# A change to a kernel

A Trainium2 kernel in raw Bass. Each change is traced through the code before it is run; then its result is given, and at the end why.

## The inputs

From the reference program:

~~~python
kernel_name = 'mk_dlrm_tower_d1_rec_r8_a6b819'
~~~

The reference program's inputs, by name, type and shape:

~~~text
dense_ctx: float32 [1024, 16]
ids: int32 [1024, 32]
tbl_0: float32 [1000, 32]
tbl_1: float32 [12500, 32]
tbl_2: float32 [1000, 32]
tbl_3: float32 [1000, 32]
tbl_4: float32 [12500, 32]
tbl_5: float32 [1000, 32]
tbl_6: float32 [12500, 32]
tbl_7: float32 [12500, 32]
tbl_8: float32 [12500, 32]
tbl_9: float32 [12500, 32]
tbl_10: float32 [1250, 32]
tbl_11: float32 [1000, 32]
tbl_12: float32 [125000, 32]
tbl_13: float32 [1250, 32]
tbl_14: float32 [125000, 32]
tbl_15: float32 [1000, 32]
tbl_16: float32 [125000, 32]
tbl_17: float32 [1250, 32]
tbl_18: float32 [1250, 32]
tbl_19: float32 [1000, 32]
tbl_20: float32 [1250, 32]
tbl_21: float32 [1250, 32]
tbl_22: float32 [1250, 32]
tbl_23: float32 [12500, 32]
tbl_24: float32 [1250, 32]
tbl_25: float32 [1250, 32]
tbl_26: float32 [125000, 32]
tbl_27: float32 [125000, 32]
tbl_28: float32 [1000, 32]
tbl_29: float32 [1000, 32]
tbl_30: float32 [1000, 32]
tbl_31: float32 [12500, 32]
W_top1: float32 [272, 512]
b_top1: float32 [512]
W_top2: float32 [512, 256]
b_top2: float32 [256]
W_top3: float32 [256, 1]
L0_rec_filter_0: float32 [1, 1024, 128]
L0_rec_filter_1: float32 [1, 4096, 128]
~~~

## The kernel

This version passes the check below. Parts that the changes do not touch are left out, as marked.

~~~python
import concourse.bass as bass
from concourse import mybir
from contextlib import ExitStack
F32 = mybir.dt.float32
F32R = mybir.dt.float32r
I32 = mybir.dt.int32
ALU = mybir.AluOpType
ACT = mybir.ActivationFunctionType
B, F, D = 1024, 32, 32
N = 128
P = 128
BT = B // P
DG = 4
TPB = D // DG
T = BT * TPB
C = DG * P
CHUNKS = 4
HG = C // N
GROUPS = F // HG
HALF = GROUPS // 2
A_BANKS, D_BANKS = 2, 3
FIRST_BANK = 2
PAIRS = DG * HALF
Z0_AT, HI0_AT, LO0_AT = 14, 0, 0
Z_AT, HI_AT, LO_AT = (1, 4, 7), (3, 6, 9), (3, 6, 9)
L1_AT = {3: (0,), 5: (1,), 8: (2,), 11: (3, 4)}
P_AT, P_LO_AT, SUM1_AT, BASE_AT, SUM2_AT = 12, 12, 13, 13, 10
FOUR = 4
SQUARES_TILE, SQUARES_AT = FOUR - 2, 15
FOLD1_AT, FOLD2_AT = (2, 5), (2, 5)
TURN_TILE, TURN_AT, TURN_OUT_AT = TPB - 3, (0, 11), (1, 12)
KEEP_AT = (2, 5, 8, 10)
GATHERED_FIRST = 46
EARLY = 22
ROLLED_BY_ACT = ((0, 0), (0, 4))
ROLLED_BY_DVE = ((0, 1), (0, 2), (0, 3), (1, 0), (1, 1), (1, 2), (1, 3), (1, 4))
POOL_OPS = 3 * DG + 2
SPLIT_HIGH_AT = {(T - 6, 14): (0,), (T - 5, 14): (1,), (T - 4, 14): (2,), (T - 3, 14): (3,), (T - 2, 14): (4, 5),
                 (T - 2, 15): (6,), (T - 1, 0): (7,), (T - 1, 2): (8,), (T - 1, 3): (9,), (T - 1, 5): (10,),
                 (T - 1, 7): (11,)}
SPLIT_LOW_AT = {(T - 6, 15): (0,), (T - 5, 15): (1,), (T - 4, 15): (2,), (T - 3, 15): (3,), (T - 1, 1): (4,),
                (T - 1, 6): (5,), (T - 1, 9): (6,)}
SPLIT_LOW_NEEDS = (1, 2, 3, 4, 7, 11, 12)
WEIGHTS_WITH = T - 5
FEATURES2_AT = 12
H1, H2, DENSE = 512, 256, 16
TOWER_STEPS = H1 // P + H2 // P + 1
HALF_B = 512
def build_cin_tower(nc, dense_t, ids, tables, w0_pairs, w0_swapped, w0_last, w1, wt1, bt1, wt2, bt2, wt3, out):
    ctx = ExitStack()
    with ctx:
        def sb(name, shape, dt=F32):
            return ctx.enter_context(nc.sbuf_tensor(name, shape, dt))
        def sem(name):
            return ctx.enter_context(nc.semaphore(name))
        x_rows = nc.dram_tensor("x_rows", (F + F // 2, T * C), F32, kind="Internal").ap()
        w1h = sb("w1h", [P, F, N], F32R)
# ... lines 58 to 67 left out
        x_four = sb("x_four", [FOUR * F, C])
        sq_hi = sb("sq_hi", [FOUR * F, C], F32R)
        sq_lo = sb("sq_lo", [FOUR * F, C], F32R)
# ... lines 71 to 80 left out
        sum1 = sb("sum1", [P, 2 * C])
        zeros = sb("zeros", [P, C])
        sum2 = sb("sum2", [P, DG * N])
        fold1 = sb("fold1", [P, C // 2])
        fold2 = sb("fold2", [P, DG * N // 2])
        feat1 = sb("feat1", [P, BT, P])
        feat2_rows = sb("feat2_rows", [P, BT, N])
# ... lines 88 to 95 left out
        flat = "p a b -> p (a b)"
# ... lines 97 to 113 left out
        d_bank = [ctx.enter_context(nc.psum_tensor(f"d_bank{i}", [P, HG, N], F32)) for i in range(D_BANKS)]
        a_bank = [ctx.enter_context(nc.psum_tensor(f"a_bank{i}", [P, HG, N], F32)) for i in range(A_BANKS)]
        l1_bank = ctx.enter_context(nc.psum_tensor("l1_bank", [P, C], F32))
        x_bank = ctx.enter_context(nc.psum_tensor("x_bank", [P, C], F32))
        z_bank = ctx.enter_context(nc.psum_tensor("z_bank", [P, C], F32))
        whole_banks = [*(bank_[:, :, :].rearrange(flat) for bank_ in (*d_bank, *a_bank)),
                       l1_bank[:, :], x_bank[:, :], z_bank[:, :]]
        first_turn = (z_bank[:, :], l1_bank[:, :])
        early = [bank_[:, :, :].rearrange(flat) for bank_ in (a_bank[0], d_bank[0], a_bank[1], d_bank[1])]
        spread_bank = (early, [x_bank[:, :], *early[1:]])
        tower_bank = (early[2], z_bank[:, :], x_bank[:, :], early[0])
        def product_place(t, k):
            if t == 0:
                return spread_bank[0][k]
            if t == 1:
                return xb[:, 1, k + 1, :]
            return x_bank[:, :] if k == CHUNKS - 1 else z_bank[:, :]
        def rolled(t, c):
            return xb[:, t, c, :] if c else rolled_base[:, t, :]
        def roll_part(t, c, fields):
            first = 0 if c == 0 else CHUNKS * (c - 1) + 1
            rows = landing[0][:, first + fields.start:first + fields.stop, DG * t:DG * (t + 1)]
            part, field, d_step = (list(step) for step in rows.ap)
            return (rolled(t, c).rearrange("p (j q f) -> p q f j", q=4, f=F)[:, :, fields, :],
                    bass.AP(rows.tensor, rows.offset, [part, [field[0] if c else 0, 4], field, d_step]))
        def early_fields(c):
            if c == 0:
                return (slice(0, EARLY),)
            first = CHUNKS * (c - 1) + 1
            return slice(0, EARLY - first - 3), slice(F - first, F)
        def late_fields(c):
            if c == 0:
                return slice(EARLY, F)
            first = CHUNKS * (c - 1) + 1
            return slice(EARLY - first - 3, F - first)
# ... lines 149 to 172 left out
        base_in_sbuf = sem("base_in_sbuf")
        turned = sem("turned")
        turned_out = sem("turned_out")
        e_ready = sem("e_ready")
        base_in_psum = sem("base_in_psum")
        z_ready = sem("z_ready")
        z_hi_ready = sem("z_hi_ready")
        z_lo_ready = sem("z_lo_ready")
        squared = sem("squared")
        stack_ready = sem("stack_ready")
        four_squared = sem("four_squared")
        four_split = sem("four_split")
# ... lines 185 to 187 left out
        p_lo_ready = sem("p_lo_ready")
        d_done = sem("d_done")
        a_done = sem("a_done")
        sum1_cleared = sem("sum1_cleared")
        sum1_added = sem("sum1_added")
        d_added = sem("d_added")
        a_scaled = sem("a_scaled")
        pool_summed = sem("pool_summed")
        combined = sem("combined")
        rows_folded = sem("rows_folded")
        cols_folded = sem("cols_folded")
# ... lines 199 to 206 left out
        def wait(eng, semaphore, value):
            if value > 0:
                eng.wait_ge(semaphore, value)
        def group_no(t, at):
            return PAIRS * t + at
        def a_no(t, at):
            return group_no(t, at) % A_BANKS
        def d_no(t, at):
            return (group_no(t, at) + FIRST_BANK) % D_BANKS
        def pool_steps(t, k):
            return POOL_OPS * t + k
        def all_gathered(b):
            return 16 * (F * (b // 2 + 1) - (0 if b % 2 else EARLY))
        def turns_in(t):
            return t % TPB == TURN_TILE and t // TPB + 1 < BT
        def squares_in(t):
            if t == 0:
                return 0
            return (t + 2) // FOUR if t % FOUR == SQUARES_TILE and t + 2 < T else None
        def kept(t):
            return len(KEEP_AT) * t // TPB + 1
        def loads_of(t):
            return 80 * (t // 2)
# ... lines 230 to 248 left out
            def rolls(first, copies, rows_apart, t):
                cols = x_rows[first:first + F, bass.ds(t * C, C)]
                whole = cols.ap if isinstance(cols.ap, list) else list(cols.ap)
                row, col = list(whole[0]), list(whole[1])
                return bass.AP(cols.tensor, cols.offset, [[rows_apart * row[0], copies], row, col])
# ... lines 254 to 319 left out
            def add(out_, in0, in1):
                nc.gpsimd.tensor_tensor(out_, in0, in1, ALU.add).then_inc(pool_summed, 1)
            def tile(t):
                for j in range(DG):
                    ring = HALF * (j % 2)
                    at = 3 * j
                    for half in range(2):
                        pool.wait_ge(d_added, group_no(t, HALF * j + 2 * half + 2))
                        if half == 0:
                            wait(pool, pool_summed, pool_steps(t, at))
                        add(pair[:, half, :], mixed[:, ring + 2 * half, :], mixed[:, ring + 2 * half + 1, :])
                    pool.wait_ge(pool_summed, pool_steps(t, at + 2))
                    add(a_sum[:, j, :], pair[:, 0, :], pair[:, 1, :])
                    if GATHERED_FIRST + DG * t + j < BT * F:
                        gather(GATHERED_FIRST + DG * t + j)
                pool.wait_ge(pool_summed, pool_steps(t, 3 * DG))
                add(a_sum[:, :, 0:2 * N], a_sum[:, :, 0:2 * N], a_sum[:, :, 2 * N:4 * N])
                pool.wait_ge(pool_summed, pool_steps(t, 3 * DG + 1))
                wait(pool, combined, t - 1)
                add(a_part[:, t % 2, :, :], a_sum[:, :, 0:N], a_sum[:, :, N:2 * N])
# ... lines 340 to 344 left out
        def _(act):
# ... lines 346 to 355 left out
            def turn_out(b, half, turn):
                wait(act, x_rows_out, 128 * b)
                act.wait_ge(turned, 2 * b + half + 1)
                nc.scalar.activation(x_t[:, half * DG:(half + 1) * DG, :].rearrange("p g b -> p (g b)"),
                                     turn, ACT.Copy).then_inc(turned_out, 1)
            def keep_scalars(b, piece):
                act.wait_ge(gathered[b % 2], all_gathered(b))
                pieces = len(KEEP_AT)
                tiles, rows = TPB // pieces, D // pieces
                at = (b % 2) * TPB + piece * tiles
                ring = e_ring[:, at:at + tiles, :].rearrange("p g (j f) -> p (g j) f", f=F)
                nc.scalar.activation(ring, landing[b % 2][:, 0:F, piece * rows:(piece + 1) * rows].rearrange(
                    "p f d -> p d f"), ACT.Copy).then_inc(e_ready, 1)
            def layer1_out(t):
                act.wait_ge(l1_done, t + 1)
                nc.scalar.activation(p_hi[:, t % 2, :], l1_bank[:, :], ACT.Relu).then_inc(p_ready, 1)
            def base(t):
                act.wait_ge(loaded[t % 2], loads_of(t))
                act.wait_ge(z_lo_ready, CHUNKS * t)
                if turns_in(t - 2):
                    act.wait_ge(turned_out, 2 * ((t - 2) // TPB + 2))
                nc.scalar.activation(x_bank[:, :], xb[:, t % 2, 0, :], ACT.Copy).then_inc(base_in_psum, 1)
            def high_part(t, k):
                act.wait_ge(z_ready, CHUNKS * t + k + 1)
                wait(act, l1_done, t)
                nc.scalar.activation(z_hi[:, k, :], product_place(t, k), ACT.Copy).then_inc(z_hi_ready, 1)
            def square_four(n, t):
                act.wait_ge(four_in, 16 * (n + 1))
                act.wait_ge(sum1_added, t + 1 if t == 0 else t + 2)
                nc.scalar.activation(l1_bank[:, :], x_four[:, :], ACT.Square).then_inc(four_squared, 1)
                if n > 0:
                    act.wait_ge(stacked[0], 48 * (FOUR * n // 2 - 1))
                    act.wait_ge(stacked[1], 48 * (FOUR * n // 2))
                nc.scalar.activation(sq_hi[:, :], x_four[:, :], ACT.Square).then_inc(four_squared, 1)
            def square_first(step):
                if step == 0:
                    act.wait_ge(base_in_sbuf, 1)
                    nc.scalar.activation(x_bank[F:2 * F, :], xb[F:2 * F, 0, 0, :], ACT.Square).then_inc(squared, 1)
                else:
                    nc.scalar.activation(z_stack[:, 0, :], xb[0:3 * F, 0, 0, :], ACT.Square).then_inc(squared, 1)
            def relu_layer2(t):
                act.wait_ge(pool_summed, pool_steps(t, POOL_OPS))
                act.wait_ge(z_lo_ready, CHUNKS * (t + 3) - 1 if t + 2 < T else CHUNKS * T)
                nc.scalar.activation(z_bank[:, :], a_part[:, t % 2, :, :].rearrange(flat), ACT.Relu).then_inc(relued, 1)
            def tile(t):
                act.wait_ge(e_ready, kept(t))
                for at in range(PAIRS):
                    j, g, n = at // HALF, at % HALF, group_no(t, at)
                    act.wait_ge(a_done, n + 1)
                    wait(act, d_added, n + 1 - 2 * HALF)
                    for h in range(HG):
                        field = j * F + 2 * HG * g + h
                        last = nc.scalar.activation(scaled[:, at % (2 * HALF), h * N:(h + 1) * N],
                                                    a_bank[a_no(t, at)][:, h, :], ACT.Copy,
                                                    scale=e_ring[:, t % (2 * TPB), field:field + 1])
                    last.then_inc(a_scaled, 1)
                    if t == 0 and at in KEEP_AT[1:]:
                        keep_scalars(0, KEEP_AT.index(at))
                    if turns_in(t) and at == TURN_OUT_AT[0]:
                        turn_out(t // TPB + 1, 0, l1_bank[:, :])
                    if turns_in(t) and at == TURN_OUT_AT[1]:
                        turn_out(t // TPB + 1, 1, x_bank[:, :])
                    if t // TPB + 1 < BT and t % TPB == TURN_TILE + 1 and at in KEEP_AT:
                        keep_scalars(t // TPB + 1, KEEP_AT.index(at))
                    if t + 1 < T:
                        if at == HI0_AT and t > 0:
                            high_part(t + 1, 0)
                        if at in HI_AT:
                            high_part(t + 1, HI_AT.index(at) + 1)
                        if at == P_AT:
                            layer1_out(t + 1)
                    if at == SUM2_AT and t > 0:
                        relu_layer2(t - 1)
                    if t + 2 < T and at == BASE_AT:
                        base(t + 2)
                    if squares_in(t) is not None and at == (1 if t == 0 else SQUARES_AT):
                        square_four(squares_in(t), t)
                    for k in SPLIT_HIGH_AT.get((t, at), ()):
                        split_high(k)
                    if t + 1 == T and at == FEATURES2_AT - 2:
                        features2_high(0)
            def split_high(k):
                if k == 0:
                    act.wait_ge(tower_in, 6 * 16)
                if k > 4:
                    act.wait_ge(tower_hi, k)
                if k == 7:
                    act.wait_ge(l1_done, T)
                if k == 9:
                    act.wait_ge(dense_in, 16)
                if k == 11:
                    act.wait_ge(cols_folded, BT)
                dst, src = (
                    (wt1h[:, 0, :], wt1_sb[:, 0, :]),
                    (wt1h[:, 1, :], wt1_sb[:, 1, :]),
                    (wt2h[:, 0:2, :], wt2_sb[:, 0:2, :]),
                    (wt2h[:, 2:4, :], wt2_sb[:, 2:4, :]),
                    (wd_stack[:, :], zeros[0:3 * F, :]),
                    (wd_stack[0:DENSE, :], wt1_dense),
                    (wd_stack[F:F + DENSE, :], wt1_dense),
                    (z_stack[:, 0, :], zeros[0:3 * F, :]),
                    (z_stack[:, 1, :], zeros[0:3 * F, :]),
                    (dense_stack[0:DENSE, :], dense_sb),
                    (dense_stack[2 * F:2 * F + DENSE, :], dense_sb),
                    (feat1h[:, 0:HALF_B], feat1_cols[:, 0:HALF_B]))[k]
                nc.scalar.activation(dst, src, ACT.Copy).then_inc(tower_hi, 1)
            def features2_high(half):
                act.wait_ge(rows_turned, half + 1)
                nc.scalar.activation(feat2h[:, half * HALF_B:(half + 1) * HALF_B], l1_bank[:, :],
                                     ACT.Copy).then_inc(feat_hi, 1)
            def base_out(t, from_bank):
                act.wait_ge(spread, t * (CHUNKS + 1) + 1)
                nc.scalar.activation(xb[:, t, 0, :], from_bank, ACT.Copy).then_inc(base_in_sbuf, 1)
            def roll_early(t, c):
                for fields in early_fields(c):
                    to, of = roll_part(t, c, fields)
                    nc.scalar.activation(to, of, ACT.Copy).then_inc(rolled_early, 1)
            def roll(t, c):
                to, of = roll_part(t, c, late_fields(c))
                nc.scalar.activation(to, of, ACT.Copy).then_inc(rolled_act, 1)
# ... lines 476 to 484 left out
            for t, c in ROLLED_BY_ACT:
                roll(t, c)
            base_out(0, x_bank[:, :])
            turn_out(0, 1, first_turn[1])
            high_part(0, 0)
            for step in range(2):
                square_first(step)
            for k in range(1, CHUNKS):
                high_part(0, k)
            keep_scalars(0, 0)
            layer1_out(0)
            base_out(1, z_bank[:, :])
            high_part(1, 0)
            for t in range(T):
                tile(t)
# ... lines 500 to 526 left out
        def _(dve):
# ... lines 528 to 537 left out
            nc.vector.tensor_tensor(w0_stack[2 * F:3 * F, :], w0c, w0_stack[0:F, :].bitcast(F32),
                                    ALU.subtract).then_inc(w0_ready, 1)
            nc.vector.memset(zeros[:, :], 0.0)
            for half in range(2):
                nc.vector.memset(sum1[:, half * C:(half + 1) * C], 0.0).then_inc(sum1_cleared, 1)
            for k, bank_ in enumerate(whole_banks):
                fields = slice(HG * k, HG * (k + 1))
                dve.wait_ge(w1_hi_ready, k + 1)
# ... lines 546 to 549 left out
            def products(t, k):
                if t < 2:
                    dve.wait_ge(base_in_sbuf, t + 1)
                    dve.wait_ge(spread, t * (CHUNKS + 1) + k + 2)
                    one, other = spread_bank[t][k], xb[:, t, 0, :]
                else:
                    dve.wait_ge(base_in_psum, t - 1)
                    one, other = x_bank[:, :], xb[:, t % 2, k + 1, :]
                    if k == CHUNKS - 1:
                        dve.wait_ge(z_ready, CHUNKS * t + k)
                    else:
                        dve.wait_ge(z_lo_ready, CHUNKS * t + k if k else CHUNKS * (t - 1) + CHUNKS - 1)
                        if k == 0:
                            wait(dve, combined, t - 2)
                nc.vector.tensor_tensor(product_place(t, k), one, other, ALU.mult).then_inc(z_ready, 1)
            def low_product(t, k):
                dve.wait_ge(z_hi_ready, CHUNKS * t + k + 1)
                nc.vector.tensor_tensor(z_lo[:, k, :], product_place(t, k), z_hi[:, k, :].bitcast(F32),
                                        ALU.subtract).then_inc(z_lo_ready, 1)
            def stack_low_first():
                dve.wait_ge(squared, 2)
                nc.vector.tensor_tensor(z_stack[F:2 * F, 0, :], x_bank[F:2 * F, :],
                                        z_stack[F:2 * F, 0, :].bitcast(F32),
                                        ALU.subtract).then_inc(stack_ready, 1)
            def low_four(n):
                dve.wait_ge(four_squared, 2 * (n + 1))
                nc.vector.tensor_tensor(sq_lo[:, :], l1_bank[:, :], sq_hi[:, :].bitcast(F32),
                                        ALU.subtract).then_inc(four_split, 1)
            def low_part(t):
                dve.wait_ge(p_ready, t + 1)
                nc.vector.scalar_tensor_tensor(out=p_lo[:, t % 2, :], in0=l1_bank[:, :], scalar=0.0,
                                               in1=p_hi[:, t % 2, :].bitcast(F32), op0=ALU.max,
                                               op1=ALU.subtract).then_inc(p_lo_ready, 1)
            def sum_layer1(t):
                wait(dve, sum1_added, t)
                dve.wait_ge(sum1_cleared, t // TPB + 1)
                at = (t // TPB % 2) * C
                new = sum1[:, at:at + C]
                nc.vector.scalar_tensor_tensor(out=new, in0=l1_bank[:, :], scalar=0.0, in1=new,
                                               op0=ALU.max, op1=ALU.add).then_inc(sum1_added, 1)
            def fold_layer1(b, step):
                at = (b & 1) * C
                if step == 0:
                    dve.wait_ge(sum1_added, TPB * (b + 1))
                    nc.vector.tensor_tensor(fold1[:, :], sum1[:, bass.ds(at, C // 2)],
                                            sum1[:, bass.ds(at + C // 2, C // 2)], ALU.add).then_inc(cols_folded, 1)
                else:
                    dve.wait_ge(cols_folded, 2 * b + 1)
                    nc.vector.tensor_tensor(feat1[:, bass.ds(b, 1), :].rearrange(flat), fold1[:, 0:P],
                                            fold1[:, P:2 * P], ALU.add).then_inc(cols_folded, 1)
                    nc.vector.tensor_copy(sum1[:, bass.ds(at, C)], zeros[:, :]).then_inc(sum1_cleared, 1)
            def sum_layer2(t):
                if t + 1 < T:
                    dve.wait_ge(relued, t + 1)
                    new = z_bank[:, :]
                else:
                    dve.wait_ge(pool_summed, pool_steps(t, POOL_OPS))
                    new = a_part[:, t % 2, :, :].rearrange(flat)
                if t % TPB == 0:
                    nc.vector.tensor_scalar(sum2[:, :], new, 0.0, None, ALU.max).then_inc(combined, 1)
                else:
                    wait(dve, combined, t)
                    nc.vector.scalar_tensor_tensor(out=sum2[:, :], in0=new, scalar=0.0, in1=sum2[:, :],
                                                   op0=ALU.max, op1=ALU.add).then_inc(combined, 1)
            def fold_layer2(b, step):
                if step == 0:
                    dve.wait_ge(combined, TPB * (b + 1))
                    nc.vector.tensor_tensor(fold2[:, :], sum2[:, 0:2 * N], sum2[:, 2 * N:4 * N],
                                            ALU.add).then_inc(rows_folded, 1)
                else:
                    dve.wait_ge(rows_folded, 2 * b + 1)
                    nc.vector.tensor_tensor(feat2_rows[:, bass.ds(b, 1), :].rearrange(flat), fold2[:, 0:N],
                                            fold2[:, N:2 * N], ALU.add).then_inc(rows_folded, 1)
            def tile(t):
                dve.wait_ge(e_ready, kept(t))
                for at in range(PAIRS):
                    j, g, n = at // HALF, at % HALF, group_no(t, at)
                    slot = at % (2 * HALF)
                    if g == 0:
                        wait(dve, pool_summed, pool_steps(t, 3 * j - 4) if j >= 2 else
                             pool_steps(t - 1, 3 * j + 8) if t > 0 else 0)
                    dve.wait_ge(d_done, n + 1)
                    dve.wait_ge(a_scaled, n + 1)
                    for h in range(HG):
                        field = j * F + 2 * HG * g + HG + h
                        cols = slice(h * N, (h + 1) * N)
                        last = nc.vector.scalar_tensor_tensor(
                            out=mixed[:, slot, cols], in0=d_bank[d_no(t, at)][:, h, :],
                            scalar=e_ring[:, t % (2 * TPB), field:field + 1], in1=scaled[:, slot, cols],
                            op0=ALU.mult, op1=ALU.add)
                    last.then_inc(d_added, 1)
                    if t + 1 < T:
                        if at == LO0_AT:
                            low_product(t + 1, 0)
                        if at in Z_AT and t > 0:
                            products(t + 1, Z_AT.index(at) + 1)
                        if at in LO_AT:
                            low_product(t + 1, LO_AT.index(at) + 1)
                        if at == P_LO_AT:
                            low_part(t + 1)
                        if at == SUM1_AT:
                            sum_layer1(t + 1)
                    if t + 2 < T and at == Z0_AT:
                        products(t + 2, 0)
                    if squares_in(t) is not None and at == (2 if t == 0 else SQUARES_AT):
                        low_four(squares_in(t))
                    for k in SPLIT_LOW_AT.get((t, at), ()):
                        split_low(k)
                    if t + 1 == T and at == FEATURES2_AT:
                        features_low(0, 2)
                    if at == SUM2_AT and t > 0:
                        sum_layer2(t - 1)
                    if t > TPB and t % TPB == 1 and at in FOLD2_AT:
                        fold_layer2(t // TPB - 1, FOLD2_AT.index(at))
                    if t > TPB and t % TPB == 2 and at in FOLD1_AT:
                        fold_layer1(t // TPB - 1, FOLD1_AT.index(at))
            def split_low(k):
                dve.wait_ge(tower_hi, SPLIT_LOW_NEEDS[k])
                dst, full, high = (
                    (wt1l[:, 0, :], wt1_sb[:, 0, :], wt1h[:, 0, :]),
                    (wt1l[:, 1, :], wt1_sb[:, 1, :], wt1h[:, 1, :]),
                    (wt2l[:, 0:2, :], wt2_sb[:, 0:2, :], wt2h[:, 0:2, :]),
                    (wt2l[:, 2:4, :], wt2_sb[:, 2:4, :], wt2h[:, 2:4, :]),
                    (wd_stack[2 * F:2 * F + DENSE, :], wt1_dense, wd_stack[0:DENSE, :]),
                    (dense_stack[F:F + DENSE, :], dense_sb, dense_stack[0:DENSE, :]),
                    (feat1l[:, 0:HALF_B], feat1_cols[:, 0:HALF_B], feat1h[:, 0:HALF_B]))[k]
                nc.vector.tensor_tensor(dst, full, high.bitcast(F32), ALU.subtract).then_inc(tower_lo, 1)
            def features_low(half, layer):
                cols = slice(half * HALF_B, (half + 1) * HALF_B)
                dve.wait_ge(feat_hi, 1 if half == 0 else 1 + layer)
                dst, full, high = ((feat1l[:, cols], feat1_cols[:, cols], feat1h[:, cols]) if layer == 1 else
                                   (feat2l[:, cols], l1_bank[:, :], feat2h[:, cols]))
                nc.vector.tensor_tensor(dst, full, high.bitcast(F32), ALU.subtract).then_inc(feat_lo, 1)
# ... lines 683 to 690 left out
            for t, c in ROLLED_BY_DVE:
                to, of = roll_part(t, c, late_fields(c))
                nc.vector.tensor_copy(to, of).then_inc(rolled_dve, 1)
            for k in range(CHUNKS):
                products(0, k)
            for k in range(CHUNKS):
                low_product(0, k)
            stack_low_first()
            low_part(0)
            sum_layer1(0)
            for k in range(CHUNKS):
                products(1, k)
            for t in range(T):
# ... lines 704 to 713 left out
        def _(pe):
            def transposes(b, half, turn):
                for k in range(4):
                    f = 4 * (half * 4 + k)
                    last = nc.tensor.transpose(turn[:, k * P:(k + 1) * P],
                                               landing[b % 2][:, f:f + 4, :].rearrange("p f d -> p (f d)"),
                                               ident[:, :])
                last.then_inc(turned, 1)
            def spread_fields(t, c, bank_):
                turns = rolled(t, c)
                if (t, c) in ROLLED_BY_ACT:
                    pe.wait_ge(rolled_act, ROLLED_BY_ACT.index((t, c)) + 1)
                else:
                    pe.wait_ge(rolled_dve, ROLLED_BY_DVE.index((t, c)) + 1)
                for j in range(DG):
                    last = nc.tensor.transpose(bank_[:, j * P:(j + 1) * P], turns[:, j * P:(j + 1) * P], ident[:, :])
                last.then_inc(spread, 1)
            def layer1(t, k):
                if k == 0:
                    wait(pe, sum1_added, t)
                    if t == 0:
                        pe.wait_ge(turned_out, 2)
                    elif turns_in(t - 1):
                        pe.wait_ge(turned_out, 2 * ((t - 1) // TPB + 1) + 1)
                    if t > 0:
                        pe.wait_ge(four_split, t // FOUR + 1)
                if k < CHUNKS:
                    pe.wait_ge(z_lo_ready, CHUNKS * t + k + 1)
                    nc.tensor.matmul(l1_bank[:, :], w0h[:, k, :], z_hi[:, k, :], start=k == 0, stop=False)
                    nc.tensor.matmul(l1_bank[:, :], w0l[:, k, :], z_hi[:, k, :], start=False, stop=False)
                    nc.tensor.matmul(l1_bank[:, :], w0h[:, k, :], z_lo[:, k, :], start=False, stop=False)
                else:
                    if t == 0:
                        pe.wait_ge(stack_ready, 1)
                    else:
                        pe.wait_ge(stacked[t % 2], 48 * ((t + 1) // 2))
                    nc.tensor.matmul(l1_bank[:, :], w0_stack[:, :], z_stack[:, t % 2, :], start=False,
                                     stop=True).then_inc(l1_done, 1)
            def group(bank_, j, h, par):
                cols = slice(j * P, (j + 1) * P)
                o = bank_[:, :, :].rearrange(flat)
                hi = w1h[:, h:h + HG, :].rearrange("p a b -> p (a b)")
                lo = w1l[:, h:h + HG, :].rearrange("p a b -> p (a b)")
                nc.tensor.matmul(o, p_hi[:, par, cols], hi, start=True, stop=False)
                nc.tensor.matmul(o, p_hi[:, par, cols], lo, start=False, stop=False)
                return nc.tensor.matmul(o, p_lo[:, par, cols], hi, start=False, stop=True)
            def turn_features(half):
                pe.wait_ge(rows_folded, (half + 1) * BT)
                wait(pe, feat_lo, half)
                for k in range(DG):
                    last = nc.tensor.transpose(l1_bank[:, k * P:(k + 1) * P], feat2_rows[:, half * DG + k, :],
                                               ident[:, :])
                last.then_inc(rows_turned, 1)
            def tile(t):
                pe.wait_ge(p_ready, t + 1)
                pe.wait_ge(p_lo_ready, t + 1)
                for at in range(PAIRS):
                    j, g, n = at // HALF, at % HALF, group_no(t, at)
                    wait(pe, a_scaled, n + 1 - A_BANKS)
                    if n == 1:
                        pe.wait_ge(z_ready, CHUNKS + 3)
                    group(a_bank[a_no(t, at)], j, 2 * HG * g, t % 2).then_inc(a_done, 1)
                    wait(pe, d_added, n + 1 - D_BANKS)
                    if n in (1, 2):
                        pe.wait_ge(z_ready, CHUNKS + 2 * n)
                    group(d_bank[d_no(t, at)], j, 2 * HG * g + HG, t % 2).then_inc(d_done, 1)
                    if t + 1 == T and at == 1:
                        pe.wait_ge(sum1_added, T)
                        turn_features(0)
                    if turns_in(t):
                        b = t // TPB + 1
                        if at == TURN_AT[0]:
                            pe.wait_ge(gathered[b % 2], all_gathered(b))
                            pe.wait_ge(sum1_added, t + 1)
                            transposes(b, 0, l1_bank[:, :])
                    if t + 1 < T:
                        for k in L1_AT.get(at, ()):
                            layer1(t + 1, k)
                    if turns_in(t) and at == TURN_AT[1]:
                        pe.wait_ge(z_lo_ready, CHUNKS * (t + 2))
                        transposes(t // TPB + 1, 1, x_bank[:, :])
            pe.wait_ge(ident_made, 2)
            pe.wait_ge(w1_ready, len(whole_banks))
            pe.wait_ge(gathered_early, 16 * EARLY)
            transposes(0, 0, first_turn[0])
            pe.wait_ge(rolled_early, 2 * sum(len(early_fields(c)) for c in range(CHUNKS + 1)))
            spread_fields(0, 0, x_bank[:, :])
            for k in range(CHUNKS):
                spread_fields(0, k + 1, spread_bank[0][k])
            pe.wait_ge(gathered[0], all_gathered(0))
            transposes(0, 1, first_turn[1])
            pe.wait_ge(w0_ready, 1)
            for k in range(CHUNKS + 1):
                layer1(0, k)
            spread_fields(1, 0, z_bank[:, :])
            for k in range(CHUNKS):
                spread_fields(1, k + 1, spread_bank[1][k])
            for t in range(T):
                tile(t)
            pe.wait_ge(combined, T - 1)
            step = 0
            def bank_of(step, rows):
                wait(pe, tower_out, step - 4)
                if step == 3:
                    pe.wait_ge(a_scaled, PAIRS * T)
                return tower_bank[step % 4][0:rows, :]
# ... lines 820 to 852 left out
def kernel(**inputs):
# ... lines 854 to 860 left out
    def chunked(rows):
        return np.ascontiguousarray(w0[rows.ravel()].reshape(CHUNKS, P, N).transpose(1, 0, 2))
# ... lines 863 to 875 left out
    def declare(name, a):
        return nc.dram_tensor(f"in_{name}", a.shape, mybir.dt.from_np(a.dtype), kind="ExternalInput").ap()
    args = {name: declare(name, a) for name, a in arrays.items()}
    args["tables"] = [declare(name, a) for name, a in tables.items()]
    args["out"] = nc.dram_tensor("out_y", (B, 1), F32, kind="ExternalOutput").ap()
# ... lines 881 to 885 left out
~~~

## The check

Each version is built for the chip and then run in the instruction-level simulator with its race detector on. The run must end, and the outputs must be finite and agree with the reference within bounds. A version can fail by a data race, a semaphore race, a deadlock, NaN or inf, wrong values, a read of memory that it has not written, or a refusal by the build. The simulator fills memory that was never written with NaN and refuses most reads of bytes that still belong to an earlier tile. The race detector takes semaphore waits and drains, with what follows from them, as order. Queue order serves between TensorE's matmuls and transposes, except in the row-tile case below; on another engine it does not order a compute instruction's write after an earlier compute instruction's read, whatever the distance. It also counts as data races, when nothing orders them, two engines on one PSUM bank and 32-partition quadrant, reads included; two matmuls from different row tiles of one tiling mode into one bank and quadrant; and two Pool instructions in which different Q7 cores both read or both write the same 16 partitions, the cores being counted from each operand's start partition. A wait on an engine's compute instruction covers its earlier compute instructions. Most reads of SBUF or PSUM bytes last written under another tensor's name are refused, padding included.

## Change 1, to the kernel above

~~~diff
--- before.py
+++ after.py
@@ -21,28 +21,29 @@
 A_BANKS, D_BANKS = 2, 3
 FIRST_BANK = 2
 PAIRS = DG * HALF
-Z0_AT, HI0_AT, LO0_AT = 14, 0, 0
-Z_AT, HI_AT, LO_AT = (1, 4, 7), (3, 6, 9), (3, 6, 9)
-L1_AT = {3: (0,), 5: (1,), 8: (2,), 11: (3, 4)}
-P_AT, P_LO_AT, SUM1_AT, BASE_AT, SUM2_AT = 12, 12, 13, 13, 10
+Z0_AT, HI0_AT, LO0_AT = 13, 15, 15
+Z_AT, HI_AT, LO_AT = (0, 3, 6), (2, 5, 8), (2, 5, 8)
+L1_AT = {4: (0,), 6: (1,), 9: (2,), 11: (3, 4)}
+P_AT, P_LO_AT, SUM1_AT, BASE_AT, SUM2_AT = 12, 12, 1, 13, 11
 FOUR = 4
-SQUARES_TILE, SQUARES_AT = FOUR - 2, 15
-FOLD1_AT, FOLD2_AT = (2, 5), (2, 5)
-TURN_TILE, TURN_AT, TURN_OUT_AT = TPB - 3, (0, 11), (1, 12)
-KEEP_AT = (2, 5, 8, 10)
+SQUARES_TILE, SQUARES_AT, FIRST_SQUARES_AT = FOUR - 2, 7, 3
+FOLD_AT, FOLD2_TILE, FOLD1_TILE = (7, 9), 1, 3
+TURN_TILE, TURN_AT, TURN_OUT_AT = TPB - 3, (8, 11), (10, 12)
+KEEP_AT = (1, 4, 9, 10)
 GATHERED_FIRST = 46
 EARLY = 22
+WARM_MATMULS = 10
 ROLLED_BY_ACT = ((0, 0), (0, 4))
 ROLLED_BY_DVE = ((0, 1), (0, 2), (0, 3), (1, 0), (1, 1), (1, 2), (1, 3), (1, 4))
 POOL_OPS = 3 * DG + 2
 SPLIT_HIGH_AT = {(T - 6, 14): (0,), (T - 5, 14): (1,), (T - 4, 14): (2,), (T - 3, 14): (3,), (T - 2, 14): (4, 5),
                  (T - 2, 15): (6,), (T - 1, 0): (7,), (T - 1, 2): (8,), (T - 1, 3): (9,), (T - 1, 5): (10,),
                  (T - 1, 7): (11,)}
-SPLIT_LOW_AT = {(T - 6, 15): (0,), (T - 5, 15): (1,), (T - 4, 15): (2,), (T - 3, 15): (3,), (T - 1, 1): (4,),
+SPLIT_LOW_AT = {(T - 5, 4): (0,), (T - 4, 4): (1,), (T - 3, 4): (2,), (T - 2, 4): (3,), (T - 1, 1): (4,),
                 (T - 1, 6): (5,), (T - 1, 9): (6,)}
 SPLIT_LOW_NEEDS = (1, 2, 3, 4, 7, 11, 12)
 WEIGHTS_WITH = T - 5
-FEATURES2_AT = 12
+FEATURES2_AT, TURN_FEATURES_AT = 12, 4
 H1, H2, DENSE = 512, 256, 16
 TOWER_STEPS = H1 // P + H2 // P + 1
 HALF_B = 512
@@ -118,9 +119,9 @@
         z_bank = ctx.enter_context(nc.psum_tensor("z_bank", [P, C], F32))
         whole_banks = [*(bank_[:, :, :].rearrange(flat) for bank_ in (*d_bank, *a_bank)),
                        l1_bank[:, :], x_bank[:, :], z_bank[:, :]]
-        first_turn = (z_bank[:, :], l1_bank[:, :])
+        first_turn = (z_bank[:, :], d_bank[FIRST_BANK][:, :, :].rearrange(flat))
         early = [bank_[:, :, :].rearrange(flat) for bank_ in (a_bank[0], d_bank[0], a_bank[1], d_bank[1])]
-        spread_bank = (early, [x_bank[:, :], *early[1:]])
+        spread_bank = (early, [*early[1:], x_bank[:, :]])
         tower_bank = (early[2], z_bank[:, :], x_bank[:, :], early[0])
         def product_place(t, k):
             if t == 0:
@@ -188,7 +189,7 @@
         p_lo_ready = sem("p_lo_ready")
         d_done = sem("d_done")
         a_done = sem("a_done")
-        sum1_cleared = sem("sum1_cleared")
+        fold_staged = sem("fold_staged")
         sum1_added = sem("sum1_added")
         d_added = sem("d_added")
         a_scaled = sem("a_scaled")
@@ -217,6 +218,14 @@
             return POOL_OPS * t + k
         def all_gathered(b):
             return 16 * (F * (b // 2 + 1) - (0 if b % 2 else EARLY))
+        def folds_in(t):
+            if t > TPB and t % TPB == FOLD2_TILE:
+                return t // TPB - 1, 2
+            if t > TPB and t % TPB == FOLD1_TILE:
+                return t // TPB - 1, 1
+            return None
+        def fold_no(b, layer, step):
+            return 4 * b + (0 if layer == 2 else 2) + step + 1
         def turns_in(t):
             return t % TPB == TURN_TILE and t // TPB + 1 < BT
         def squares_in(t):
@@ -381,12 +390,29 @@
                 nc.scalar.activation(z_hi[:, k, :], product_place(t, k), ACT.Copy).then_inc(z_hi_ready, 1)
             def square_four(n, t):
                 act.wait_ge(four_in, 16 * (n + 1))
-                act.wait_ge(sum1_added, t + 1 if t == 0 else t + 2)
-                nc.scalar.activation(l1_bank[:, :], x_four[:, :], ACT.Square).then_inc(four_squared, 1)
+                if t == 0:
+                    act.wait_ge(base_in_sbuf, 2)
+                else:
+                    act.wait_ge(z_lo_ready, CHUNKS * (t + 2) - 1)
+                nc.scalar.activation(z_bank[:, :], x_four[:, :], ACT.Square).then_inc(four_squared, 1)
                 if n > 0:
                     act.wait_ge(stacked[0], 48 * (FOUR * n // 2 - 1))
                     act.wait_ge(stacked[1], 48 * (FOUR * n // 2))
                 nc.scalar.activation(sq_hi[:, :], x_four[:, :], ACT.Square).then_inc(four_squared, 1)
+            def stage_fold(t, step):
+                b, layer = folds_in(t)
+                if step == 0:
+                    act.wait_ge(z_lo_ready, CHUNKS * (t + 2) - 1)
+                if layer == 2:
+                    act.wait_ge(combined, TPB * (b + 1))
+                    wait(act, rows_folded, 2 * b + step)
+                    src = (sum2[:, 0:2 * N], fold2[:, 0:N])[step]
+                else:
+                    act.wait_ge(sum1_added, TPB * (b + 1))
+                    wait(act, cols_folded, 2 * b + step)
+                    at = (b % 2) * C
+                    src = (sum1[:, at:at + C // 2], fold1[:, 0:P])[step]
+                nc.scalar.activation(z_bank[:, 0:(2 * N, N)[step]], src, ACT.Copy).then_inc(fold_staged, 1)
             def square_first(step):
                 if step == 0:
                     act.wait_ge(base_in_sbuf, 1)
@@ -396,6 +422,13 @@
             def relu_layer2(t):
                 act.wait_ge(pool_summed, pool_steps(t, POOL_OPS))
                 act.wait_ge(z_lo_ready, CHUNKS * (t + 3) - 1 if t + 2 < T else CHUNKS * T)
+                if squares_in(t + 1) is not None:
+                    act.wait_ge(four_split, squares_in(t + 1) + 1)
+                if folds_in(t + 1) is not None:
+                    b, layer = folds_in(t + 1)
+                    act.wait_ge(rows_folded if layer == 2 else cols_folded, 2 * b + 2)
+                if turns_in(t + 1):
+                    act.wait_ge(turned_out, 2 * ((t + 1) // TPB + 1) + 1)
                 nc.scalar.activation(z_bank[:, :], a_part[:, t % 2, :, :].rearrange(flat), ACT.Relu).then_inc(relued, 1)
             def tile(t):
                 act.wait_ge(e_ready, kept(t))
@@ -412,23 +445,26 @@
                     if t == 0 and at in KEEP_AT[1:]:
                         keep_scalars(0, KEEP_AT.index(at))
                     if turns_in(t) and at == TURN_OUT_AT[0]:
-                        turn_out(t // TPB + 1, 0, l1_bank[:, :])
-                    if turns_in(t) and at == TURN_OUT_AT[1]:
-                        turn_out(t // TPB + 1, 1, x_bank[:, :])
+                        turn_out(t // TPB + 1, 0, z_bank[:, :])
+                    if folds_in(t) is not None and at in FOLD_AT:
+                        stage_fold(t, FOLD_AT.index(at))
                     if t // TPB + 1 < BT and t % TPB == TURN_TILE + 1 and at in KEEP_AT:
                         keep_scalars(t // TPB + 1, KEEP_AT.index(at))
                     if t + 1 < T:
-                        if at == HI0_AT and t > 0:
-                            high_part(t + 1, 0)
                         if at in HI_AT:
                             high_part(t + 1, HI_AT.index(at) + 1)
                         if at == P_AT:
                             layer1_out(t + 1)
                     if at == SUM2_AT and t > 0:
                         relu_layer2(t - 1)
-                    if t + 2 < T and at == BASE_AT:
-                        base(t + 2)
-                    if squares_in(t) is not None and at == (1 if t == 0 else SQUARES_AT):
+                    if turns_in(t) and at == TURN_OUT_AT[1]:
+                        turn_out(t // TPB + 1, 1, x_bank[:, :])
+                    if t + 2 < T:
+                        if at == BASE_AT:
+                            base(t + 2)
+                        if at == HI0_AT:
+                            high_part(t + 2, 0)
+                    if squares_in(t) is not None and at == (FIRST_SQUARES_AT if t == 0 else SQUARES_AT):
                         square_four(squares_in(t), t)
                     for k in SPLIT_HIGH_AT.get((t, at), ()):
                         split_high(k)
@@ -485,15 +521,16 @@
             for t, c in ROLLED_BY_ACT:
                 roll(t, c)
             base_out(0, x_bank[:, :])
+            high_part(0, 0)
+            high_part(0, 1)
+            square_first(0)
+            high_part(0, 2)
+            high_part(0, 3)
+            square_first(1)
+            base_out(1, z_bank[:, :])
             turn_out(0, 1, first_turn[1])
-            high_part(0, 0)
-            for step in range(2):
-                square_first(step)
-            for k in range(1, CHUNKS):
-                high_part(0, k)
             keep_scalars(0, 0)
             layer1_out(0)
-            base_out(1, z_bank[:, :])
             high_part(1, 0)
             for t in range(T):
                 tile(t)
@@ -538,8 +575,6 @@
             nc.vector.tensor_tensor(w0_stack[2 * F:3 * F, :], w0c, w0_stack[0:F, :].bitcast(F32),
                                     ALU.subtract).then_inc(w0_ready, 1)
             nc.vector.memset(zeros[:, :], 0.0)
-            for half in range(2):
-                nc.vector.memset(sum1[:, half * C:(half + 1) * C], 0.0).then_inc(sum1_cleared, 1)
             for k, bank_ in enumerate(whole_banks):
                 fields = slice(HG * k, HG * (k + 1))
                 dve.wait_ge(w1_hi_ready, k + 1)
@@ -561,6 +596,8 @@
                         dve.wait_ge(z_lo_ready, CHUNKS * t + k if k else CHUNKS * (t - 1) + CHUNKS - 1)
                         if k == 0:
                             wait(dve, combined, t - 2)
+                            if t == 2:
+                                dve.wait_ge(four_split, 1)
                 nc.vector.tensor_tensor(product_place(t, k), one, other, ALU.mult).then_inc(z_ready, 1)
             def low_product(t, k):
                 dve.wait_ge(z_hi_ready, CHUNKS * t + k + 1)
@@ -582,22 +619,29 @@
                                                op1=ALU.subtract).then_inc(p_lo_ready, 1)
             def sum_layer1(t):
                 wait(dve, sum1_added, t)
-                dve.wait_ge(sum1_cleared, t // TPB + 1)
                 at = (t // TPB % 2) * C
                 new = sum1[:, at:at + C]
-                nc.vector.scalar_tensor_tensor(out=new, in0=l1_bank[:, :], scalar=0.0, in1=new,
-                                               op0=ALU.max, op1=ALU.add).then_inc(sum1_added, 1)
+                if t % TPB == 0:
+                    wait(dve, cols_folded, 2 * (t // TPB - 1) if t >= 2 * TPB else 0)
+                    nc.vector.tensor_scalar(new, l1_bank[:, :], 0.0, None, ALU.max).then_inc(sum1_added, 1)
+                else:
+                    nc.vector.scalar_tensor_tensor(out=new, in0=l1_bank[:, :], scalar=0.0, in1=new,
+                                                   op0=ALU.max, op1=ALU.add).then_inc(sum1_added, 1)
+            def lower(b, layer, step, rest):
+                if b + 1 == BT:
+                    return rest
+                dve.wait_ge(fold_staged, fold_no(b, layer, step))
+                return z_bank[:, 0:(2 * N, N)[step]]
             def fold_layer1(b, step):
-                at = (b & 1) * C
+                at = (b % 2) * C
                 if step == 0:
                     dve.wait_ge(sum1_added, TPB * (b + 1))
-                    nc.vector.tensor_tensor(fold1[:, :], sum1[:, bass.ds(at, C // 2)],
-                                            sum1[:, bass.ds(at + C // 2, C // 2)], ALU.add).then_inc(cols_folded, 1)
+                    nc.vector.tensor_tensor(fold1[:, :], lower(b, 1, 0, sum1[:, at:at + C // 2]),
+                                            sum1[:, at + C // 2:at + C], ALU.add).then_inc(cols_folded, 1)
                 else:
                     dve.wait_ge(cols_folded, 2 * b + 1)
-                    nc.vector.tensor_tensor(feat1[:, bass.ds(b, 1), :].rearrange(flat), fold1[:, 0:P],
+                    nc.vector.tensor_tensor(feat1[:, b, :], lower(b, 1, 1, fold1[:, 0:P]),
                                             fold1[:, P:2 * P], ALU.add).then_inc(cols_folded, 1)
-                    nc.vector.tensor_copy(sum1[:, bass.ds(at, C)], zeros[:, :]).then_inc(sum1_cleared, 1)
             def sum_layer2(t):
                 if t + 1 < T:
                     dve.wait_ge(relued, t + 1)
@@ -614,11 +658,11 @@
             def fold_layer2(b, step):
                 if step == 0:
                     dve.wait_ge(combined, TPB * (b + 1))
-                    nc.vector.tensor_tensor(fold2[:, :], sum2[:, 0:2 * N], sum2[:, 2 * N:4 * N],
+                    nc.vector.tensor_tensor(fold2[:, :], lower(b, 2, 0, sum2[:, 0:2 * N]), sum2[:, 2 * N:4 * N],
                                             ALU.add).then_inc(rows_folded, 1)
                 else:
                     dve.wait_ge(rows_folded, 2 * b + 1)
-                    nc.vector.tensor_tensor(feat2_rows[:, bass.ds(b, 1), :].rearrange(flat), fold2[:, 0:N],
+                    nc.vector.tensor_tensor(feat2_rows[:, b, :], lower(b, 2, 1, fold2[:, 0:N]),
                                             fold2[:, N:2 * N], ALU.add).then_inc(rows_folded, 1)
             def tile(t):
                 dve.wait_ge(e_ready, kept(t))
@@ -638,20 +682,23 @@
                             scalar=e_ring[:, t % (2 * TPB), field:field + 1], in1=scaled[:, slot, cols],
                             op0=ALU.mult, op1=ALU.add)
                     last.then_inc(d_added, 1)
+                    if t == 0 and at == 0:
+                        low_product(1, 0)
+                    if at == SUM1_AT:
+                        sum_layer1(t)
                     if t + 1 < T:
-                        if at == LO0_AT:
-                            low_product(t + 1, 0)
                         if at in Z_AT and t > 0:
                             products(t + 1, Z_AT.index(at) + 1)
                         if at in LO_AT:
                             low_product(t + 1, LO_AT.index(at) + 1)
                         if at == P_LO_AT:
                             low_part(t + 1)
-                        if at == SUM1_AT:
-                            sum_layer1(t + 1)
-                    if t + 2 < T and at == Z0_AT:
-                        products(t + 2, 0)
-                    if squares_in(t) is not None and at == (2 if t == 0 else SQUARES_AT):
+                    if t + 2 < T:
+                        if at == Z0_AT:
+                            products(t + 2, 0)
+                        if at == LO0_AT:
+                            low_product(t + 2, 0)
+                    if squares_in(t) is not None and at == (FIRST_SQUARES_AT if t == 0 else SQUARES_AT):
                         low_four(squares_in(t))
                     for k in SPLIT_LOW_AT.get((t, at), ()):
                         split_low(k)
@@ -659,10 +706,9 @@
                         features_low(0, 2)
                     if at == SUM2_AT and t > 0:
                         sum_layer2(t - 1)
-                    if t > TPB and t % TPB == 1 and at in FOLD2_AT:
-                        fold_layer2(t // TPB - 1, FOLD2_AT.index(at))
-                    if t > TPB and t % TPB == 2 and at in FOLD1_AT:
-                        fold_layer1(t // TPB - 1, FOLD1_AT.index(at))
+                    if folds_in(t) is not None and at in FOLD_AT:
+                        b, layer = folds_in(t)
+                        (fold_layer2 if layer == 2 else fold_layer1)(b, FOLD_AT.index(at))
             def split_low(k):
                 dve.wait_ge(tower_hi, SPLIT_LOW_NEEDS[k])
                 dst, full, high = (
@@ -697,7 +743,6 @@
                 low_product(0, k)
             stack_low_first()
             low_part(0)
-            sum_layer1(0)
             for k in range(CHUNKS):
                 products(1, k)
             for t in range(T):
@@ -728,15 +773,12 @@
                 for j in range(DG):
                     last = nc.tensor.transpose(bank_[:, j * P:(j + 1) * P], turns[:, j * P:(j + 1) * P], ident[:, :])
                 last.then_inc(spread, 1)
+            def warm(matmuls):
+                for _ in range(matmuls):
+                    nc.tensor.matmul(l1_bank[:, :], w1h[:, 0, :], w1h[:, 0:HG, :].rearrange(flat), start=True, stop=True)
             def layer1(t, k):
                 if k == 0:
                     wait(pe, sum1_added, t)
-                    if t == 0:
-                        pe.wait_ge(turned_out, 2)
-                    elif turns_in(t - 1):
-                        pe.wait_ge(turned_out, 2 * ((t - 1) // TPB + 1) + 1)
-                    if t > 0:
-                        pe.wait_ge(four_split, t // FOUR + 1)
                 if k < CHUNKS:
                     pe.wait_ge(z_lo_ready, CHUNKS * t + k + 1)
                     nc.tensor.matmul(l1_bank[:, :], w0h[:, k, :], z_hi[:, k, :], start=k == 0, stop=False)
@@ -770,22 +812,24 @@
                 for at in range(PAIRS):
                     j, g, n = at // HALF, at % HALF, group_no(t, at)
                     wait(pe, a_scaled, n + 1 - A_BANKS)
+                    if n == 0:
+                        pe.wait_ge(turned_out, 2)
                     if n == 1:
-                        pe.wait_ge(z_ready, CHUNKS + 3)
+                        pe.wait_ge(z_ready, CHUNKS + 2)
                     group(a_bank[a_no(t, at)], j, 2 * HG * g, t % 2).then_inc(a_done, 1)
                     wait(pe, d_added, n + 1 - D_BANKS)
-                    if n in (1, 2):
-                        pe.wait_ge(z_ready, CHUNKS + 2 * n)
+                    if n == 2:
+                        pe.wait_ge(z_ready, CHUNKS + 3)
                     group(d_bank[d_no(t, at)], j, 2 * HG * g + HG, t % 2).then_inc(d_done, 1)
-                    if t + 1 == T and at == 1:
+                    if t + 1 == T and at == TURN_FEATURES_AT:
                         pe.wait_ge(sum1_added, T)
                         turn_features(0)
                     if turns_in(t):
                         b = t // TPB + 1
                         if at == TURN_AT[0]:
                             pe.wait_ge(gathered[b % 2], all_gathered(b))
-                            pe.wait_ge(sum1_added, t + 1)
-                            transposes(b, 0, l1_bank[:, :])
+                            pe.wait_ge(z_lo_ready, CHUNKS * (t + 2) - 1)
+                            transposes(b, 0, z_bank[:, :])
                     if t + 1 < T:
                         for k in L1_AT.get(at, ()):
                             layer1(t + 1, k)
@@ -797,16 +841,19 @@
             pe.wait_ge(gathered_early, 16 * EARLY)
             transposes(0, 0, first_turn[0])
             pe.wait_ge(rolled_early, 2 * sum(len(early_fields(c)) for c in range(CHUNKS + 1)))
+            warm(WARM_MATMULS)
             spread_fields(0, 0, x_bank[:, :])
             for k in range(CHUNKS):
                 spread_fields(0, k + 1, spread_bank[0][k])
             pe.wait_ge(gathered[0], all_gathered(0))
             transposes(0, 1, first_turn[1])
+            pe.wait_ge(turned_out, 1)
+            spread_fields(1, 0, z_bank[:, :])
+            warm(WARM_MATMULS // 2)
             pe.wait_ge(w0_ready, 1)
-            for k in range(CHUNKS + 1):
-                layer1(0, k)
-            spread_fields(1, 0, z_bank[:, :])
+            layer1(0, 0)
             for k in range(CHUNKS):
+                layer1(0, k + 1)
                 spread_fields(1, k + 1, spread_bank[1][k])
             for t in range(T):
                 tile(t)
~~~

### Trace

1. Inventory of the diff.
   - Constants: step numbers of products, splits, layer1, sums, folds, turns, keeps and squares.
   - Banks: `first_turn[1]` goes from `l1_bank` to `d_bank[2]`; `spread_bank[1]` becomes d0, a1, d1, x.
   - Semaphores: `sum1_cleared` goes, `fold_staged` comes. Helpers `folds_in` and `fold_no` are new.
   - ACT: squares go to `z_bank`, `stage_fold` is new, `relu_layer2` has more waits, `high_part(t+2,0)` is at 15, the prologue is reordered.
   - DVE: `sum1` memsets go, `products(2,0)` waits on `four_split`, `sum_layer1(t)` is at 1, `lower` reads `z_bank`, `low_product(t+2,0)` is at 15, split_low moves.
   - PE: `warm`, fewer waits in `layer1`, new waits at n = 0, 1, 2, first turn half in `z_bank`, interleaved prologue.

2. Prologue banks. Tile 0 products sit in a0, d0, a1, d1. Does `spread_fields(1, k+1)` overwrite one too early? After `layer1(0,1)`, which waits `z_lo_ready` 2, d0 is written; its last reader was low_product(0,1), itself after high_part(0,1). `layer1(0,2)` waits 3 before a1, and `layer1(0,3)` waits 4 before d1. For `x_bank`, `layer1(0,4)` waits `stack_ready` 1, after the DVE read of `x_bank[F:2F]`. Each overwrite has its wait.

3. Spread counts. `spread_fields(1,0)` is the sixth, and `base_out(1)` waits 6. `products(1,k)` waits 7+k, matching the following four. `z_bank` still held turn half 0; `pe.wait_ge(turned_out, 1)` stands before it is overwritten. The call `turn_out(0,0)` is in omitted ACT lines, but the old wait for 2 needs it too.

4. First groups. n=0 uses a0 and d_bank[(0+2)%3]=d2, which holds turn half 1; `turned_out` 2 covers its read. n=1 uses a1 and d0: their readers are products(1,1) and (1,0), `z_ready` 6 and 5, and the wait is CHUNKS+2=6. n=2 uses d1: products(1,2), `z_ready` 7, and the wait is 7. The renumbering agrees with the bank rotation.

5. Prologue cycle? ACT runs high(0,0), high(0,1), square 0, high(0,2), high(0,3), square 1, base_out(1), turn_out, keep, layer1_out. PE's layer1(0,4) needs DVE's stack_low_first, which needs `squared` 2, before ACT waits on `l1_done`. DVE's low_part(0) precedes products(1,*), while PE reaches layer1(0,4) without them. high_part(1,0) needs `z_ready` 5, after DVE's low_part(0), whose p_ready came earlier on ACT. The chain ends.

6. `warm` writes `l1_bank` with [128,128] by [128,512] F32R operands from `w1h`; that is one bank. PE has waited `w1_ready` 8 for all banks, and DVE's loop waits `w1_hi_ready` k+1. No one reads `l1_bank` before layer1(0,0) restarts with `start=True`. PE write follows PE write, in queue order.

7. `z_bank` in a middle tile, t=10. products(11,0) at 13 of tile 9, hi/lo at 15, then chunk 1 at 0/2 and chunk 2 at 3/5 of tile 10. After low chunk 2, `z_lo_ready` is 4·12−1=47. square_four(3) at 7 waits `CHUNKS*(t+2)-1`=47, and DVE had waited for ACT's read first. low_four then raises `four_split` to 4; relu_layer2(9) at 11 waits squares_in(10)+1=4. sum_layer2(9) raises `combined` to 10, and products(12,0) waits `combined` 10. The whole circuit is ordered.

8. Tile 0 lacks a relu. Can squares meet products(2,0)? Square waits `base_in_sbuf` 2, so `z_bank` has been read by base_out(1). DVE products(2,0) waits `four_split` 1 explicitly, covering the DVE read and both ACT squares. Closed there.

9. Squares at 7 instead of 15: at t=2, n=1 waits stacked[0]≥48 and stacked[1]≥96, stacks of tiles 2, 1, 3. Stack 3 reuses z_stack half 1, freed by layer1(1), which belongs to tile 0. At t=6 it needs up to stack 7, freed by layer1(5) in tile 4. No printed dependency reaches past step 7. The stack and load_four issue order is left out, so that part is not settled here.

10. Turn tile t=5: PE at 8 waits `z_lo_ready` 27, after low(6,2) at 5, then transposes into `z_bank`. turn_out half 0 at 10 raises `turned_out` to 3; relu_layer2(4) waits 2·1+1=3. Half 1 in `x_bank` waits `z_lo_ready` 28, from step 8; turn_out runs at 12, and base(7) at 13 waits 4. Gathers for b=1 finish issuing at 46+4·4+1=63, in tile 4.

11. Folds. Tile 9: b=0, layer 2; ACT at 7 waits `z_lo_ready` 43 and `combined` 8, reached in tile 8. It writes 256 columns, `fold_staged` 1. DVE folds, `rows_folded` 1; ACT at 9 waits that before reusing `z_bank`, `fold_staged` 2; DVE makes `rows_folded` 2. relu_layer2(8) waits 2, so sum_layer2(8), after `relued` 9, cannot overwrite `sum2` under either read. Tile 11 gives stages 3 and 4, matching `fold_no(0,1,*)`. The last in-tile folds are t=57 and 59, b=6; b=7 takes `rest`. Squares after tile 0, folds and turns fall on tiles ≡2 mod 4, ≡1 or 3 mod 8, and ≡5 mod 8: disjoint.

12. `sum1` without the memset. Is anything read unwritten? sum_layer1(0) and (8) write with `tensor_scalar`, as do all block starts. At t=16 half 0 returns; `cols_folded` 2 is waited, after DVE's and ACT's reads in tile 11. Within a block, `sum1_added` t orders the read-modify-write. fold1's next write waits `sum1_added`, increments later than its former DVE read, and ACT's read was waited through `fold_staged`.

13. `l1_bank`. sum_layer1(t) reads it at step 1 of tile t; layer1(t+1,0) at 4 waits `sum1_added` t+1. The removed `turned_out` and `four_split` waits protected uses that have left this bank. ACT's and DVE's other reads precede p_ready and p_lo_ready, waited by PE's tile. At t=63, turn_features at 4 waits 64, produced at DVE step 1, and ACT reads at 10.

14. Early hi/lo chunk 0. high_part(t+2,0) waits `l1_done` t+2, from layer1(t+1,4) at PE step 11. z_lo follows z_hi_ready, so it inherits this. Counts: tile 0 begins low(1,0) at 0, then chunks 1 to 3, then (2,0) at 15, count 9; the last such call is t=61 for 63. Sequential.

15. Tower splits: low 0 at (T−5,4) needs high 0 at (T−6,14); low 3 at (T−2,4) needs high 3 at (T−3,14). Operands are legal: ACT and DVE write fp32 PSUM, and each DVE fold takes at most one PSUM input.

16. Weighing. The riskiest new access is `stage_fold` and the squares writing `z_bank` between products and relu; `act.wait_ge(z_lo_ready, CHUNKS * (t + 2) - 1)` closes the front, and the added waits in `relu_layer2` close the back. Only the omitted DMA order leaves a small deadlock doubt. The forecast is that the version passes.

Verdict before the run: it passes the check (chance of passing: 87 in 100).

### Result

The version failed with a data race.

~~~text
PsumBankConflict: PSUM bank conflict (core 0): DVE READ(l1_bank) and the earlier PE WRITE(l1_bank) both use PSUM bank 5, partitions 0-31, and nothing orders them: the earlier instruction is PE instruction #109 and engine DVE is only synchronized with PE instructions through #100.
Prior Instruction I-20371 :  PE Matmult out=[dt.float32@l1_bank_set:[[512, 128], [1, 512]]] in=[dt.float32r@z_lo_set:[[2048, 128], [1, 512]], dt.float32r@w0h_set:[[512, 128], [1, 128]]] start_tensor_calc=False stop_tensor_calc=False tile_size=(128, 128) tile_position=(0, 0) 
Current Instruction I-11883 : DVE TensorTensor wait:S[four_squared]>=2 out=[dt.float32r@sq_lo_set:[[512, 128], [1, 512]]] in=[dt.float32@l1_bank_set:[[512, 128], [1, 512]], dt.float32@sq_hi_set:[[512, 128], [1, 512]]] op=AluOpType.subtract  update:S[four_split]++1
~~~

## Trying a fix

The message sets DVE's `low_four(0)` (wait `four_squared` >= 2, output `sq_lo`) against a PE matmul of `z_lo` by `w0h` into `l1_bank`, bank 5. DVE is synchronized with PE only through #100; the matmul is #109. The change moved the first write of `square_four` to `z_bank`, but `low_four` still subtracts from `l1_bank`. It runs at step 3 of tile 0, where DVE has waited for layer 1 of tile 0, while PE may issue `layer1(1, k)` from step 4. The removed `four_split` wait used to hold that back. Restoring it would cure only the race: `sq_lo` would still come from layer 1 sums. The repair must read the squares in `z_bank`. The other moved pairs, turns and folds, name matching banks on both sides.

~~~diff
--- before.py
+++ after.py
@@ -611,5 +611,5 @@
             def low_four(n):
                 dve.wait_ge(four_squared, 2 * (n + 1))
-                nc.vector.tensor_tensor(sq_lo[:, :], l1_bank[:, :], sq_hi[:, :].bitcast(F32),
+                nc.vector.tensor_tensor(sq_lo[:, :], z_bank[:, :], sq_hi[:, :].bitcast(F32),
                                         ALU.subtract).then_inc(four_split, 1)
             def low_part(t):
~~~

`low_four` now reads the full squares that `four_squared` covers, and no longer touches `l1_bank`. Its read of `z_bank` is closed behind by `four_split`: `products(2, 0)` waits for 1, and `relu_layer2` waits for the count of each later squares tile. No count or space changes. What remains is the left-out DMA order around `stacked` and `four_in`, and a second fault later in the run that this early stop could have hidden. Chance of passing: 90 in 100.

The patched version passed the check.

The pass confirms that `low_four` reading `z_bank` clears the race and gives right values in the simulator; the patched version was not run on a chip. The patch cures the fault and gives up nothing of the change. One sentence of the try is false: "Restoring it would cure only the race". At tile 2 the restored wait asks `layer1(3, 0)` for only 1, already met, so `layer1(3, 2)` could still race with `low_four(1)`.

## Why change 1 failed

The deciding rule, two engines on one bank and quadrant without order, comes from the stated check. Before the change, the `four_split` wait in `layer1` kept layer 1 off `l1_bank` until the squares there had been read. The Trainium skill's PSUM page says a TensorE write meeting a VectorE read there raises `PSUM_COLLISION` and mostly gives the reader wrong data, so on a chip the read would be at risk whenever the two accesses overlap in time. With no overlap `sq_lo` would still be wrong, because `l1_bank` no longer holds the squares.

The trace in hindsight. Step 13 went wrong: "The removed `turned_out` and `four_split` waits protected uses that have left this bank." For `turned_out` that holds; for `four_split` it does not. The body of `low_four` was assumed to have moved with `square_four`, yet the diff prints no change to it.

Step 7 took `four_split` as closing the use of `z_bank` without asking which bank its producer reads. Step 8 spoke of "covering the DVE read", a read of `z_bank` that did not exist before the patched version. Step 13's list of the other `l1_bank` readers left `low_four` out, and step 16 named the squares' write to `z_bank` among the riskiest new accesses, yet only ACT's side of it was checked. Listing every remaining `l1_bank` reader against `layer1(t + 1, 0)` would have shown both the race and the wrong operand. The bank rotation in step 4 and the fold counts in step 11 recount correctly.

To carry over. When a change moves a scratch result to another PSUM bank and drops the wait that guarded the old one, quote the operand of every consumer, unchanged functions included, before accepting that the old bank is free.
